# A change to a kernel

A Trainium2 kernel in Tile. Each change is traced through the code before it is run; then its result is given, and at the end why.

## The inputs

From the reference program:

~~~python
kernel_name = 'mk_gnn_ffn_d1_gnn_r8_b8a4d5'
~~~

The reference program's inputs, by name, type and shape:

~~~text
x: float32 [1250, 768]
src: int32 [41250]
dst: int32 [41250]
L0_gnn_W1: float32 [768, 768]
L0_gnn_att_src1: float32 [768]
L0_gnn_att_dst1: float32 [768]
L0_gnn_b1: float32 [768]
L0_gnn_W2: float32 [768, 768]
L0_gnn_att_src2: float32 [768]
L0_gnn_att_dst2: float32 [768]
L0_gnn_b2: float32 [768]
L0_ffn_Wqkv: float32 [768, 2304]
L0_ffn_Wproj: float32 [768, 768]
L0_ffn_Wrouter: float32 [768, 8]
L0_ffn_W1: float32 [8, 768, 384]
L0_ffn_W2: float32 [8, 384, 768]
L0_ffn_ln1_g: float32 [768]
L0_ffn_ln1_b: float32 [768]
L0_ffn_ln2_g: float32 [768]
L0_ffn_ln2_b: float32 [768]
~~~

## The kernel

This version passes the check below.

~~~python
from contextlib import ExitStack
import concourse.bass as bass
import concourse.tile as tile
from concourse import mybir
from concourse.bass import ds
from concourse.bass_isa import ReduceOp
from concourse.masks import make_identity
from concourse._compat import with_exitstack
F32 = mybir.dt.float32
F16 = mybir.dt.float16
BF16 = mybir.dt.bfloat16
I32 = mybir.dt.int32
U16 = mybir.dt.uint16
U32 = mybir.dt.uint32
AF = mybir.ActivationFunctionType
ALU = mybir.AluOpType
AX = mybir.AxisListType
PSUM = bass.MemoryType.PSUM
BIG = 1.0e30
SLOPE = 0.2
EPS = 1.0e-5
@with_exitstack
def gnn_ffn_kernel(
    ctx: ExitStack,
    tc: tile.TileContext,
    x: bass.AP,
    src: bass.AP,
    dst: bass.AP,
    gW1: bass.AP,
    ga_src1: bass.AP,
    ga_dst1: bass.AP,
    gb1: bass.AP,
    gW2: bass.AP,
    ga_src2: bass.AP,
    ga_dst2: bass.AP,
    gb2: bass.AP,
    Wqkv: bass.AP,
    Wproj: bass.AP,
    Wrouter: bass.AP,
    W1: bass.AP,
    W2: bass.AP,
    ln1_g: bass.AP,
    ln1_b: bass.AP,
    ln2_g: bass.AP,
    ln2_b: bass.AP,
    out: bass.AP,
):
    nc = tc.nc
    N, D = x.shape
    E = src.shape[0]
    P = 128
    T = 125
    NT = N // T
    DC = D // P
    DH = D // 2
    H, HD = 12, 64
    NE = Wrouter.shape[1]
    FF = W1.shape[2]
    FC = FF // P
    HW = D + 2
    EC = E // T
    EB = 3
    SL = 64
    NP = N // 2
    PG = 25
    PARTS = [(0, 4), (4, 3), (7, 3)]
    PW = 4 * T
    CAP = 512
    REG = 10 * P
    NOWHERE = NE * REG
    assert REG >= N and CAP % P == 0
    assert EC * T == E and EC % EB == 0 and 2 * SL == P and T % PG == 0 and NT % 2 == 0
    assert NT * T == N and DC * P == D and FC * P == FF and DH <= 512
    BANKS = [(c, min(512, N - c)) for c in range(0, N, 512)]
    NCK = len(BANKS)
    CW = -(-N // NCK)
    CHUNKS = [(c, min(CW, N - c)) for c in range(0, N, CW)]
    const = ctx.enter_context(tc.tile_pool(name="const", bufs=1))
    big = ctx.enter_context(tc.tile_pool(name="big", bufs=1))
    small = ctx.enter_context(tc.tile_pool(name="small", bufs=3))
    dram = ctx.enter_context(tc.tile_pool(name="dram", bufs=1, space=bass.MemoryType.DRAM))
    keys = dram.tile([E + SL], F32, name="keys")
    xsd = dram.tile([N, D], F32, name="xsd")
    xd = dram.tile([NE * REG, D], F32, name="xd")
    ods = [dram.tile([CAP, D], F32, name=f"od{e}") for e in range(NE)]
    oo = dram.tile([REG - CAP, D], F32, name="oo")
    gate = ctx.enter_context(tc.tile_pool(name="gate", bufs=1))
    late = ctx.enter_context(ExitStack())
    wpool = late.enter_context(tc.tile_pool(name="w", bufs=1))
    ident = const.tile([P, P], F32, name="ident")
    make_identity(nc, ident)
    eps = const.tile([P, 1], F32, name="eps")
    nc.vector.memset(eps, EPS)
    iota8 = const.tile([T, NE], F32, name="iota8")
    nc.gpsimd.iota(iota8, pattern=[[1, NE]], base=0, channel_multiplier=0,
                   allow_small_or_imprecise_dtypes=True)
    def load_big_weight(w, name):
        t = wpool.tile([P, DC, D], F32, tag="w", name=name)
        nc.sync.dma_start(t, w.rearrange("(c p) f -> p c f", p=P))
        return t
    def ln_stats(row):
        st = small.tile([T, 2, 6], F32, tag="st", name="st")
        for s in range(2):
            nc.vector.bn_stats(st[:, s, :], row[:, s * DH:(s + 1) * DH])
        mv = small.tile([T, 2], F32, tag="mv", name="mv")
        nc.vector.bn_aggr(mv, st.rearrange("p a b -> p (a b)"))
        sd = small.tile([T, 1], F32, tag="sd", name="sd")
        nc.scalar.activation(sd, mv[:, 1:2], AF.Sqrt, bias=eps[:T])
        rstd = small.tile([T, 1], F32, tag="rstd", name="rstd")
        nc.vector.reciprocal(rstd, sd)
        return mv[:, 0:1], rstd
    def ln_apply(o, row, mean, rstd):
        nc.vector.tensor_scalar(o, row, mean, rstd, ALU.subtract, ALU.mult)
    def transpose_rows(psum, row, evict):
        for c0 in range(0, DC, 3):
            pt = psum.tile([P, 4, P], F32, tag="tr", name="ptr")
            for c in range(c0, c0 + 3):
                nc.tensor.transpose(pt[:, c - c0, :T], row[:, c * P:(c + 1) * P], ident[:T, :T])
            evict(c0, 3, pt)
    def affine(xT, t, i):
        def evict(c0, n, pt):
            for c in range(c0, c0 + n):
                nc.scalar.activation(xT[:, c, t * T:(t + 1) * T], pt[:, c - c0, :T], AF.Identity,
                                     scale=lnp[:, i, c:c + 1], bias=lnp[:, i + 1, c:c + 1])
        return evict
    def split_rows(eng, o, i):
        eng.dma_start(o[0:112], i[0:112])
        eng.dma_start(o[112:T], i[112:T])
    lnp = const.tile([P, 4, DC], F32, name="lnp")
    wr = const.tile([P, DC, NE], F32, name="wr")
    st0 = const.tile([T, 2, NT], F32, name="st0")
    with tc.tile_pool(name="cnt", bufs=1) as cpool:
        cnt = cpool.tile([T, NT, N], U16, name="cnt")
        with tc.tile_pool(name="edge", bufs=1) as ep, \
                tc.tile_pool(name="onehot", bufs=2) as op, \
                tc.tile_pool(name="gwork", bufs=2) as gp, \
                tc.tile_pool(name="epc", bufs=2, space=PSUM) as epc, \
                tc.tile_pool(name="gpt0", bufs=2, space=PSUM) as gpt, \
                tc.tile_pool(name="gpo0", bufs=2, space=PSUM) as gpo:
            ri = ep.tile([T, 2, EC], I32, name="ri")
            nc.sync.dma_start(ri[:, 0, :], dst.rearrange("(p e) -> p e", p=T))
            nc.scalar.dma_start(ri[:, 1, :], src.rearrange("(p e) -> p e", p=T))
            gw = load_big_weight(gW1, "gw1")
            rf = ep.tile([T, 2, EC], F32, name="rf")
            nc.vector.tensor_copy(rf, ri)
            key = ep.tile([T, EC], F32, name="key")
            nc.vector.scalar_tensor_tensor(key, rf[:, 0, :], float(N), rf[:, 1, :], op0=ALU.mult, op1=ALU.add)
            tail = ep.tile([1, SL], F32, name="tail")
            nc.vector.memset(tail, 2.0 * N * N)
            nc.scalar.dma_start(keys[E:E + SL].rearrange("(o e) -> o e", o=1), tail)
            nc.sync.dma_start(keys[0:E].rearrange("(p e) -> p e", p=T), key)
            ones = ep.tile([P, EC], F32, name="ones")
            nc.gpsimd.memset(ones, 1.0)
            node = ep.tile([T, NT], F32, name="node")
            nc.gpsimd.iota(node, pattern=[[T, NT]], base=0, channel_multiplier=1,
                           allow_small_or_imprecise_dtypes=True)
            nc.vector.tensor_scalar(node, node, float(N), None, ALU.mult)
            iota = ep.tile([P, N], F16, name="iota")
            nc.gpsimd.iota(iota, pattern=[[1, N]], base=0, channel_multiplier=0,
                           allow_small_or_imprecise_dtypes=True)
            lane = ep.tile([P, P, PG], BF16, name="lane")
            nc.gpsimd.iota(lane, pattern=[[1, P], [0, PG]], base=0, channel_multiplier=0,
                           allow_small_or_imprecise_dtypes=True)
            upto = ep.tile([P, NT], BF16, name="upto")
            nc.gpsimd.iota(upto, pattern=[[1, NT]], base=1, channel_multiplier=0,
                           allow_small_or_imprecise_dtypes=True)
            ohj = ep.tile([P, NP, 2, NT], BF16, name="ohj")
            nc.gpsimd.memset(ohj, 0.0)
            pf = gpt.tile([P, 4, P], F32, tag="tr", name="pf")
            nc.tensor.transpose(pf[:T, 0, :T], key[:, 0:1].to_broadcast([T, T]), ident[:T, :T])
            heads = ep.tile([T, T], F32, name="heads")
            nc.vector.tensor_copy(heads, pf[:T, 0, :T])
            junk = ep.tile([T, EC], F32, name="junk")
            row = ep.tile([T, NT], F32, name="row")
            for t in range(NT):
                nc.vector.scalar_tensor_tensor(junk[:, :T], heads, node[:, t:t + 1], ones[:T, :T],
                                               op0=ALU.is_lt, op1=ALU.mult, accum_out=row[:, t:t + 1])
            nc.vector.tensor_scalar(row, row, -1.0, 0.0, ALU.add, ALU.max)
            at = ep.tile([T, 2, NT], I32, name="at0")
            nc.vector.tensor_copy(at[:, 0, :], row)
            place = ep.tile([T, NT], F32, name="place")
            for t in range(NT):
                kr = op.tile([T, EC], F32, tag="kr", name="kr", bufs=3)
                nc.gpsimd.indirect_dma_start(
                    out=kr, out_offset=None, in_=keys[0:E].rearrange("(p e) -> p e", p=T),
                    in_offset=bass.IndirectOffsetOnAxis(ap=at[:, 0, t:t + 1], axis=0))
                nc.vector.scalar_tensor_tensor(junk, kr, node[:, t:t + 1], ones[:T, :],
                                               op0=ALU.is_lt, op1=ALU.mult, accum_out=place[:, t:t + 1])
            nc.vector.scalar_tensor_tensor(place, row, float(EC), place, op0=ALU.mult, op1=ALU.add)
            nc.vector.tensor_copy(at[:, 1, :], place)
            win = ep.tile([T, NT, SL], F32, name="win")
            for t in range(NT):
                kw = op.tile([T, SL], F32, tag="kw", name="kw", bufs=3)
                nc.gpsimd.indirect_dma_start(
                    out=kw, out_offset=None, in_=keys.rearrange("(e o) -> e o", o=1),
                    in_offset=bass.IndirectOffsetOnAxis(ap=at[:, 1, t:t + 1], axis=0))
                nc.vector.tensor_scalar(win[:, t, :], kw, node[:, t:t + 1], None, ALU.subtract)
            wf = win.rearrange("p t s -> p (t s)")
            ge = ep.tile([T, NT * SL], F32, name="ge")
            nc.vector.tensor_scalar(ge, wf, 0.0, None, ALU.is_ge)
            found = ep.tile([T, 1], F32, name="found")
            nc.vector.scalar_tensor_tensor(ge, wf, float(N), ge, op0=ALU.is_lt, op1=ALU.mult,
                                           accum_out=found)
            pf = gpt.tile([P, 4, P], F32, tag="tr", name="psum")
            nc.tensor.matmul(pf[:, 0, 0:1], ones[:T, :P], found, start=True, stop=True)
            good = ep.tile([P, 1], F32, name="good")
            nc.vector.tensor_scalar(good, pf[:, 0, 0:1], float(E), None, ALU.is_equal)
            turns = ep.tile([1, 1], I32, name="turns")
            nc.vector.tensor_scalar(turns, good[0:1], -float(EC // EB), float(EC // EB), ALU.mult, ALU.add)
            lt = ep.tile([P, NP], F32, name="lt")
            for u0 in range(0, NT // 2, 4):
                n = min(4, NT // 2 - u0)
                pt = gpt.tile([P, 4, P], F32, tag="tr", name="pl")
                for u in range(u0, u0 + n):
                    nc.tensor.transpose(pt[:, u - u0, :T], win[:, 2 * u:2 * u + 2, :].rearrange("p t s -> p (t s)"),
                                        ident[:T, :T])
                nc.vector.tensor_copy(lt[:, u0 * T:(u0 + n) * T].rearrange("p (u q) -> p u q", q=T), pt[:, :n, :T])
            jf = ep.tile([P, NP], F32, name="jf")
            half = (T - 1) // 2
            nc.vector.tensor_scalar(jf, lt, -float(half), 1.0 / T, ALU.add, ALU.mult)
            nc.vector.tensor_scalar(jf, jf, 12582912.0, -12582912.0, ALU.add, ALU.add)
            pb = ep.tile([P, NP], BF16, name="pb")
            nc.vector.scalar_tensor_tensor(pb, jf, -float(T), lt, op0=ALU.mult, op1=ALU.add)
            jb = ep.tile([P, NP], BF16, name="jb")
            nc.vector.tensor_scalar(jb, jf, 1.0, good, ALU.add, ALU.mult)
            for i in range(2):
                r = slice(i * SL, (i + 1) * SL)
                nc.vector.tensor_tensor(ohj[r, :, i, :], jb[r, :, None].to_broadcast([SL, NP, NT]),
                                        upto[r, None, :].to_broadcast([SL, NP, NT]), ALU.is_equal)
            for g in range(NP // PG):
                oh = op.tile([P, P, PG], BF16, tag="ohp", name="ohp")
                nc.vector.tensor_tensor(oh, pb[:, None, g * PG:(g + 1) * PG].to_broadcast([P, P, PG]),
                                        lane, ALU.is_equal)
                pf = epc.tile([P, 512], F32, tag="pc", name="pc")
                pc = pf[:, :PG * 2 * NT].rearrange("p (q i j) -> p q i j", i=2, j=NT)
                for k in range(PG):
                    nc.tensor.matmul(pc[:, k, :, :].rearrange("p i j -> p (i j)"), oh[:, :, k],
                                     ohj[:, g * PG + k, :, :].rearrange("p i j -> p (i j)"),
                                     start=True, stop=True)
                u, q0 = divmod(g * PG, T)
                o = cnt[:, :, 2 * u * T:2 * (u + 1) * T].rearrange("p j (i q) -> p q i j", i=2)
                nc.scalar.copy(o[:, q0:q0 + PG], pc[:T, :, :, :])
            def evict_to(xT, t, func=None):
                def evict(c0, n, pt):
                    o = xT[:, c0:c0 + n, t * T:(t + 1) * T]
                    if func is not None:
                        nc.scalar.activation(o, pt[:, :n, :T], func)
                    elif c0 == 0:
                        nc.scalar.copy(o, pt[:, :n, :T])
                    else:
                        nc.vector.tensor_copy(o, pt[:, :n, :T])
                return evict
            xT = big.tile([P, DC, N], F32, tag="A", name="xnT")
            for t in range(NT):
                xn = gp.tile([T, D], F32, tag="row", name="xn", bufs=4)
                eng = nc.sync if t % 2 == 0 else nc.scalar
                eng.dma_start(xn, x[t * T:(t + 1) * T, :])
                mean, rstd = ln_stats(xn)
                ln_apply(xn, xn, mean, rstd)
                transpose_rows(gpt, xn, evict_to(xT, t))
            def project(xT, w):
                h = big.tile([T, NT, HW], F32, tag="B", name="h")
                nc.vector.memset(h[:, :, D:D + 1], 1.0)
                for t in range(NT):
                    po = gpo.tile([T, 2, 512], F32, tag="po", name="ph")
                    for s in range(2):
                        for c in range(DC):
                            nc.tensor.matmul(po[:, s, :DH], xT[:, c, t * T:(t + 1) * T],
                                             w[:, c, s * DH:(s + 1) * DH],
                                             start=(c == 0), stop=(c == DC - 1))
                    nc.scalar.copy(h[:, t, :D].rearrange("p (s d) -> p s d", s=2), po[:, :, :DH])
                return h
            h = project(xT, gw)
            times = nc.values_load(turns[0:1, 0:1], min_val=0, max_val=EC // EB)
            with tc.For_i(0, times, 1) as g:
                ohd = op.tile([T, EB, N], BF16, tag="ohd", name="ohd", bufs=1)
                ohs = op.tile([T, EB, N], BF16, tag="ohs", name="ohs", bufs=1)
                for k in range(EB):
                    nc.vector.tensor_scalar(ohd[:, k, :], iota[:T], rf[:, 0, ds(g * EB + k, 1)], None,
                                            ALU.is_equal)
                    nc.vector.tensor_scalar(ohs[:, k, :], iota[:T], rf[:, 1, ds(g * EB + k, 1)], None,
                                            ALU.is_equal)
                for j in range(NT):
                    for c, w in BANKS:
                        pc = gpo.tile([T, 2, 512], F32, tag="po", name="pcs")
                        for k in range(EB):
                            nc.tensor.matmul(pc[:, 0, :w], ohs[:, k, j * T:(j + 1) * T], ohd[:, k, c:c + w],
                                             start=(k == 0), stop=(k == EB - 1))
                        nc.vector.tensor_tensor(cnt[:, j, c:c + w], cnt[:, j, c:c + w], pc[:, 0, :w], ALU.add)
            for t in range(NT):
                d = cnt[:, t, t * T:(t + 1) * T]
                nc.vector.tensor_tensor(d, d, ident[:T, :T], ALU.add)
        with tc.tile_pool(name="gwork", bufs=2) as gp, \
                tc.tile_pool(name="gvec", bufs=1) as gv, \
                tc.tile_pool(name="gpo", bufs=2, space=PSUM) as gpo, \
                tc.tile_pool(name="gpt", bufs=3, space=PSUM) as gpt:
            def columns_to_rows(cols, o):
                for t0 in range(0, NT, 4):
                    n = min(4, NT - t0)
                    pt = gpt.tile([P, 4, P], F32, tag="tr", name="pes")
                    for t in range(t0, t0 + n):
                        nc.tensor.transpose(pt[:T, t - t0, :T], cols[:, t:t + 1].to_broadcast([T, T]),
                                            ident[:T, :T])
                    nc.vector.tensor_copy(o[:, t0 * T:(t0 + n) * T].rearrange("p (a b) -> p a b", b=T),
                                          pt[:T, :n, :T])
            def gat_layer(layer, h, a_src, a_dst, b):
                vec = gv.tile([T, 3, D], F32, tag="vec", name=f"vec{layer}")
                for i, a in enumerate((a_src, a_dst, b)):
                    nc.scalar.dma_start(vec[:, i, :], bass.AP(tensor=a.tensor, offset=a.offset,
                                                              ap=[[0, T], [1, D]]))
                es = gv.tile([T, 2, NT], F32, tag="es", name=f"es{layer}")
                most = gv.tile([T, N], F32, tag="most", name=f"most{layer}")
                for t in range(NT):
                    for i in range(2):
                        scr = gp.tile([T, D], F32, tag="row", name="scr")
                        nc.vector.scalar_tensor_tensor(scr, h[:, t, :D], 1.0, vec[:, i, :],
                                                       op0=ALU.mult, op1=ALU.mult,
                                                       accum_out=es[:, i, t:t + 1])
                    am = gp.tile([T, N], F32, tag="am", name="am")
                    nc.gpsimd.tensor_scalar(am, cnt[:, t, :], 0.0, -BIG, ALU.is_equal, ALU.mult)
                    if t == 0:
                        nc.vector.tensor_scalar(most, am, es[:, 0, t:t + 1], None, ALU.add)
                    else:
                        nc.vector.scalar_tensor_tensor(most, am, es[:, 0, t:t + 1], most,
                                                       op0=ALU.add, op1=ALU.max)
                mx = gv.tile([T, NT], F32, tag="mx", name="mx")
                for t0 in range(0, NT, 4):
                    n = min(4, NT - t0)
                    pt = gpt.tile([P, 4, P], F32, tag="tr", name="pmx")
                    for t in range(t0, t0 + n):
                        nc.tensor.transpose(pt[:T, t - t0, :T], most[:, t * T:(t + 1) * T], ident[:T, :T])
                    nc.vector.tensor_reduce(mx[:, t0:t0 + n], pt[:T, :n, :T], AX.X, ALU.max)
                ed = es[:, 1, :]
                nc.vector.tensor_add(mx, mx, ed)
                nc.vector.scalar_tensor_tensor(mx, mx, SLOPE, mx, op0=ALU.mult, op1=ALU.max)
                cd = gv.tile([T, 3, NT], F32, tag="cd", name="cd")
                nc.vector.tensor_sub(cd[:, 0, :], ed, mx)
                nc.vector.scalar_tensor_tensor(cd[:, 1, :], ed, SLOPE, mx, op0=ALU.mult, op1=ALU.subtract)
                nc.vector.tensor_scalar(cd[:, 2, :], es[:, 0, :], SLOPE, None, ALU.mult)
                rows = gv.tile([T, 2, N], F32, tag="rows", name="rows")
                for i in range(2):
                    columns_to_rows(cd[:, i, :], rows[:, i, :])
                for d0, nd in PARTS:
                    cs = slice(d0 * T, (d0 + nd) * T)
                    ws = []
                    for j in range(NT):
                        e = gp.tile([T, 2, PW], F32, tag="e", name="e")
                        nc.scalar.activation(e[:, 0, :nd * T], rows[:, 0, cs], AF.Exp, bias=es[:, 0, j:j + 1])
                        nc.scalar.activation(e[:, 1, :nd * T], rows[:, 1, cs], AF.Exp, bias=cd[:, 2, j:j + 1])
                        nc.vector.scalar_tensor_tensor(e[:, 0, :nd * T], e[:, 0, :nd * T], 1.0, e[:, 1, :nd * T],
                                                       op0=ALU.min, op1=ALU.max)
                        wt = gp.tile([T, PW], F32, tag="wt", name="wt", bufs=14)
                        nc.vector.scalar_tensor_tensor(wt[:, :nd * T], e[:, 0, :nd * T], 1.0, cnt[:, j, cs],
                                                       op0=ALU.min, op1=ALU.mult)
                        ws.append(wt)
                    for d in range(d0, d0 + nd):
                        po = gpo.tile([T, 2, 512], F32, tag="po", name="pagg")
                        for s in range(2):
                            for j in range(NT):
                                nc.tensor.matmul(po[:, s, :DH + s], ws[j][:, (d - d0) * T:(d - d0 + 1) * T],
                                                 h[:, j, s * DH:(s + 1) * DH + s],
                                                 start=(j == 0), stop=(j == NT - 1))
                        rz = small.tile([T, 1], F32, tag="rz", name="rz")
                        nc.vector.reciprocal(rz, po[:, 1, DH:DH + 1])
                        o = gp.tile([T, D], F32, tag="row", name="o")
                        nc.vector.scalar_tensor_tensor(
                            o.rearrange("p (s d) -> p s d", s=2), po[:, :, :DH], rz,
                            vec[:, 2, :].rearrange("p (s d) -> p s d", s=2), op0=ALU.mult, op1=ALU.add)
                        yield d, o
            x1T = None
            for t, o in gat_layer(1, h, ga_src1, ga_dst1, gb1):
                if t == 0:
                    x1T = big.tile([P, DC, N], F32, tag="A", name="x1T")
                    gw = load_big_weight(gW2, "gw2")
                transpose_rows(gpt, o, evict_to(x1T, t, AF.Relu))
            h = project(x1T, gw)
            for i, a in enumerate((ln1_g, ln1_b, ln2_g, ln2_b)):
                nc.scalar.dma_start(lnp[:, i, :], a.rearrange("(c p) -> p c", p=P))
            nc.scalar.dma_start(wr, Wrouter.rearrange("(c p) e -> p c e", p=P))
            for t, o in gat_layer(2, h, ga_src2, ga_dst2, gb2):
                if t == 0:
                    yT = big.tile([P, DC, N], F32, tag="A", name="yT")
                    wv = wpool.tile([P, DC, D], F32, tag="w", name="wv")
                    nc.sync.dma_start(wv, Wqkv[:, 2 * D:3 * D].rearrange("(c p) f -> p c f", p=P))
                xr = gp.tile([T, D], F32, tag="xr", name="xres")
                nc.sync.dma_start(xr, x[t * T:(t + 1) * T, :])
                nc.vector.tensor_add(xr, xr, o)
                nc.scalar.dma_start(xsd[t * T:(t + 1) * T, :], xr)
                mean, rstd = ln_stats(xr)
                nc.vector.tensor_copy(st0[:, 0, t:t + 1], mean)
                nc.vector.tensor_copy(st0[:, 1, t:t + 1], rstd)
                y = gp.tile([T, D], F32, tag="row", name="y")
                ln_apply(y, xr, mean, rstd)
                mean, rstd = ln_stats(y)
                ln_apply(y, y, mean, rstd)
                transpose_rows(gpt, y, affine(yT, t, 0))
    attn = late.enter_context(tc.tile_pool(name="attn", bufs=1))
    aT = attn.tile([P, DC, N], F32, name="aT")
    with tc.tile_pool(name="att", bufs=2) as ap, \
            tc.tile_pool(name="aps", bufs=2, space=PSUM) as aps, \
            tc.tile_pool(name="apm", bufs=1, space=PSUM) as apm, \
            tc.tile_pool(name="apa", bufs=1, space=PSUM) as apa:
        heads = [slice(i * HD, (i + 1) * HD) for i in range(2)]
        BW = 105
        NB = 4
        NS = 9
        def pair_psum(name):
            return aps.tile([P, 2, 512], F32, tag="s", name=name)
        zero = ap.tile([P, D], F32, name="zero", bufs=1)
        nc.gpsimd.memset(zero, 0.0)
        for e in range(NE):
            nc.gpsimd.dma_start(xd[e * REG:(e + 1) * REG, :].rearrange("(p r) d -> p r d", p=P),
                                zero[:, None, :].to_broadcast([P, REG // P, D]))
        v = big.tile([T, NT, D], F32, tag="B", name="v")
        for t in range(NT):
            pv = pair_psum("pv")
            for s in range(2):
                for c in range(DC):
                    nc.tensor.matmul(pv[:T, s, :DH], yT[:, c, t * T:(t + 1) * T],
                                     wv[:, c, s * DH:(s + 1) * DH],
                                     start=(c == 0), stop=(c == DC - 1))
            nc.scalar.copy(v[:, t, :].rearrange("p (s d) -> p s d", s=2), pv[:T, :, :DH])
        wp = load_big_weight(Wproj, "wp")
        onesf = ap.tile([T, HD], F32, name="onesf", bufs=1)
        nc.vector.memset(onesf, 1.0)
        def queries_keys(p):
            wqk = ap.tile([P, DC, 2, P], F32, tag="wqk", name="wqk", bufs=1)
            for i in range(2):
                nc.sync.dma_start(wqk[:, :, i, :], Wqkv[:, i * D + p * P:i * D + (p + 1) * P].rearrange(
                    "(c p) f -> p c f", p=P))
            qk = ap.tile([P, 2, N], F32, tag="qk", name="qk")
            yield qk
            for c0, w in CHUNKS:
                pq = pair_psum("pq")
                for i in range(2):
                    for c in range(DC):
                        nc.tensor.matmul(pq[:, i, :w], wqk[:, c, i, :], yT[:, c, c0:c0 + w],
                                         start=(c == 0), stop=(c == DC - 1))
                    if i == 1:
                        nc.scalar.mul(qk[:, 0, c0:c0 + w], pq[:, 0, :w], HD ** -0.5)
                        nc.vector.tensor_copy(qk[:, 1, c0:c0 + w], pq[:, 1, :w])
                    yield None
        class Unit:
            def __init__(self, p, k, qk):
                self.p, self.qk = p, qk
                self.c0, self.w = CHUNKS[k]
                self.starts = [min(b * BW, self.w - BW) for b in range(NB)]
                self.s = []
            def scores(self, j):
                w = self.w
                st = pair_psum("st")
                for i, r in enumerate(heads):
                    nc.tensor.matmul(st[:T, i, :w], self.qk[r, 1, j * T:(j + 1) * T],
                                     self.qk[r, 0, self.c0:self.c0 + w], start=True, stop=True)
                s = ap.tile([T, 2, CW], F32, tag="sT", name="sT", bufs=14)
                nc.scalar.copy(s[:, :, :w], st[:T, :, :w])
                self.s.append(s)
                if j == 1:
                    self.most = ap.tile([T, 2, CW], F32, tag="most", name="most")
                if j > 0:
                    prev = self.s[0] if j == 1 else self.most
                    nc.vector.tensor_tensor(self.most[:, :, :w], prev[:, :, :w], st[:T, :, :w], ALU.max)
            def top(self):
                pt = pair_psum("ptop").rearrange("p i (b k) -> p i b k", b=NB)
                for i in range(2):
                    for b, q in enumerate(self.starts):
                        nc.tensor.transpose(pt[:BW, i, b, :T], self.most[:, i, q:q + BW], ident[:T, :T])
                self.m = small.tile([BW, 2, NB], F32, tag="m", name="m")
                nc.vector.tensor_reduce(self.m, pt[:BW, :, :, :T], AX.X, ALU.max)
            def row(self):
                self.mb = apm.tile([P, 2, 512], F32, tag="mb", name="mb")
                for i in range(2):
                    for b, q in enumerate(self.starts):
                        nc.tensor.transpose(self.mb[:T, i, q:q + BW], self.m[:, i, b:b + 1].to_broadcast([BW, T]),
                                            ident[:BW, :BW])
            def weights(self, j):
                w, s = self.w, self.s[j]
                nc.vector.tensor_tensor(s[:, :, :w], s[:, :, :w], self.mb[:T, :, :w], ALU.subtract)
                nc.scalar.activation(s[:, :, :w], s[:, :, :w], AF.Exp)
                if j == 1:
                    self.acc = ap.tile([T, 2, CW], F32, tag="acc", name="acc")
                if 0 < j < NS:
                    prev = self.s[0] if j == 1 else self.acc
                    nc.gpsimd.tensor_tensor(self.acc[:, :, :w], prev[:, :, :w], s[:, :, :w], ALU.add)
            def values(self, j):
                w, s = self.w, self.s[j]
                if j == 0:
                    self.pav = apa.tile([P, 512], F32, tag="pav", name="pav")
                    self.pz = apa.tile([P, 512], F32, tag="pz", name="pz")
                for i, r in enumerate(heads):
                    hd0 = (2 * self.p + i) * HD
                    nc.tensor.matmul(self.pav[r, :w], v[:, j, hd0:hd0 + HD], s[:, i, :w],
                                     start=(j == 0), stop=(j == NT - 1))
                if j >= NS:
                    self.sums(s, j == NS, False)
                if j == NT - 1:
                    self.sums(self.acc, False, True)
            def sums(self, t, start, stop):
                for i, r in enumerate(heads):
                    nc.tensor.matmul(self.pz[r, :self.w], onesf, t[:, i, :self.w], start=start, stop=stop)
            def divide(self):
                rz = ap.tile([P, CW], F32, tag="rz", name="rz", bufs=1)
                nc.vector.reciprocal(rz[:, :self.w], self.pz[:, :self.w])
                nc.vector.tensor_tensor(aT[:, self.p, self.c0:self.c0 + self.w], self.pav[:, :self.w],
                                        rz[:, :self.w], ALU.mult)
        def go(steps):
            if steps is not None:
                next(steps, None)
        steps = queries_keys(0)
        qks = [next(steps)]
        for _ in steps:
            pass
        units = [(p, k) for p in range(DC) for k in range(NCK)]
        u = Unit(0, 0, qks[0])
        for j in range(NT):
            u.scores(j)
        steps = None
        for n, (p, k) in enumerate(units):
            if k == 0:
                steps = None
                if p + 1 < DC:
                    steps = queries_keys(p + 1)
                    qks.append(next(steps))
            u.top()
            go(steps)
            u.row()
            u.weights(0)
            go(steps)
            nxt = Unit(*units[n + 1], qks[units[n + 1][0]]) if n + 1 < len(units) else None
            for j in range(NT):
                if nxt is not None:
                    nxt.scores(j)
                if j + 1 < NT:
                    u.weights(j + 1)
                u.values(j)
            u.divide()
            u = nxt
    top = gate.tile([T, NT, 8], F32, name="top")
    atf = gate.tile([T, 2, NT], F32, name="atf")
    rank = gate.tile([T, 2, NT], F32, name="rank")
    slot = gate.tile([P, NT, 2], I32, name="slot")
    more = gate.tile([1, 1], I32, name="more")
    ones = gate.tile([T, T], F32, name="ones")
    before = gate.tile([T, T], F32, name="before")
    nc.vector.memset(ones, 1.0)
    nc.gpsimd.memset(slot, NOWHERE)
    nc.gpsimd.iota(before, pattern=[[1, T]], base=0, channel_multiplier=-1,
                   allow_small_or_imprecise_dtypes=True)
    nc.vector.tensor_scalar(before, before, 0.0, None, ALU.is_gt)
    xs = big.tile([T, NT, D], F32, tag="A", name="xs")
    first_w = big.tile([P, 2 * DC * FF], F32, tag="B", name="first_w")
    def load_expert(w, w1s, w2s):
        w1 = w[:, :DC * FF].rearrange("p (c f) -> p c f", c=DC)
        w2 = w[:, DC * FF:].rearrange("p (c f) -> p c f", c=FC)
        nc.sync.dma_start(w1, w1s)
        nc.sync.dma_start(w2, w2s)
        return w1, w2
    def expert(e):
        return W1[e].rearrange("(c p) f -> p c f", p=P), W2[e].rearrange("(c p) f -> p c f", p=P)
    with tc.tile_pool(name="proj", bufs=3, reuse_waits="tile") as pp, \
            tc.tile_pool(name="ppo", bufs=2, space=PSUM) as ppo, \
            tc.tile_pool(name="ppt", bufs=2, space=PSUM) as ppt, \
            tc.tile_pool(name="ppl", bufs=2, space=PSUM) as ppl:
        for t in range(NT):
            split_rows(nc.sync if t % 2 == 0 else nc.scalar, xs[:, t, :], xsd[t * T:(t + 1) * T, :])
        w = load_expert(first_w, *expert(0))
        normed = [pp.tile([P, D], F32, tag=f"yn{i}", name=f"yn{i}", bufs=1) for i in range(3)]
        for yn in normed:
            nc.gpsimd.memset(yn[96:P], 0.0)
        def product(t):
            po = ppo.tile([T, 2, 512], F32, tag="po", name="po")
            for s in range(2):
                for c in range(DC):
                    nc.tensor.matmul(po[:, s, :DH], aT[:, c, t * T:(t + 1) * T],
                                     wp[:, c, s * DH:(s + 1) * DH],
                                     start=(c == 0), stop=(c == DC - 1))
            y2 = pp.tile([T, D], F32, tag="y2", name="y2")
            ln_apply(y2, xs[:, t, :], st0[:, 0, t:t + 1], st0[:, 1, t:t + 1])
            o = y2.rearrange("p (s d) -> p s d", s=2)
            nc.vector.tensor_tensor(o, o, po[:, :, :DH], ALU.add)
            mean, rstd = ln_stats(y2)
            yn = normed[t % len(normed)]
            ln_apply(yn[:T], y2, mean, rstd)
            nc.vector.tensor_add(xs[:, t, :], xs[:, t, :], y2)
            return yn
        seen = None
        def route(t, yn, seen):
            fT = pp.tile([P, DC, T], F32, tag="fT", name="fT", bufs=2)
            transpose_rows(ppt, yn[:T], affine(fT, 0, 2))
            pl = ppl.tile([P, 512], F32, tag="pl", name="pl")
            for c in range(DC):
                nc.tensor.matmul(pl[:T, :NE], fT[:, c, :], wr[:, c, :],
                                 start=(c == 0), stop=(c == DC - 1))
            lg = small.tile([T, NE], F32, tag="lg", name="lg")
            nc.vector.tensor_copy(lg, pl[:T, :NE])
            nc.vector.max(top[:, t, :], lg)
            at = small.tile([T, 8], U32, tag="at", name="at")
            nc.vector.max_index(at, top[:, t, :], lg)
            nc.vector.tensor_copy(atf[:, :, t], at[:, 0:2])
            oh = small.tile([T, 2, NE], F32, tag="oh", name="oh")
            for i in range(2):
                nc.vector.tensor_scalar(oh[:, i, :], iota8, atf[:, i, t:t + 1], None, ALU.is_equal)
            both = small.tile([T, NE], F32, tag="both", name="both")
            nc.vector.tensor_add(both, oh[:, 0, :], oh[:, 1, :])
            pr = ppl.tile([P, 512], F32, tag="pl", name="prk")
            nc.tensor.matmul(pr[:T, :NE], before, both, start=True, stop=(t == 0))
            if t > 0:
                nc.tensor.matmul(pr[:T, :NE], ones, seen, start=False, stop=True)
            new = small.tile([T, NE], F32, tag="seen", name="seen")
            if t == 0:
                nc.vector.tensor_copy(new, both)
            else:
                nc.vector.tensor_add(new, seen, both)
            for i in range(2):
                nc.vector.scalar_tensor_tensor(oh[:, i, :], oh[:, i, :], 1.0, pr[:T, :NE],
                                               op0=ALU.mult, op1=ALU.mult, accum_out=rank[:, i, t:t + 1])
            nc.vector.scalar_tensor_tensor(slot[:T, t, :], atf[:, :, t], float(REG), rank[:, :, t],
                                           op0=ALU.mult, op1=ALU.add)
            for i in range(2):
                nc.gpsimd.indirect_dma_start(
                    out=xd, out_offset=bass.IndirectOffsetOnAxis(ap=slot[:, t, i:i + 1], axis=0),
                    in_=yn, in_offset=None, bounds_check=NE * REG - 1, oob_is_err=False)
            return new
        yns = [product(0)]
        for t in range(NT):
            if t + 1 < NT:
                yns.append(product(t + 1))
            seen = route(t, yns[t], seen)
        pn = ppl.tile([P, 512], F32, tag="pl", name="pn")
        nc.tensor.matmul(pn[:T, :NE], ones, seen, start=True, stop=True)
        most = small.tile([T, 1], F32, tag="mostn", name="mostn")
        nc.vector.tensor_reduce(most, pn[:T, :NE], AX.X, ALU.max)
        nc.vector.tensor_scalar(most, most, float(CAP), float(NE), ALU.is_gt, ALU.mult)
        nc.vector.tensor_copy(more, most[0:1])
    late.close()
    NS = CAP // P
    with tc.tile_pool(name="moe", bufs=2, reuse_waits="tile") as mp, \
            tc.tile_pool(name="gates", bufs=1, reuse_waits="tile") as gt, \
            tc.tile_pool(name="mpt", bufs=2, space=PSUM) as mpt, \
            tc.tile_pool(name="mph", bufs=2, space=PSUM) as mph, \
            tc.tile_pool(name="mpo", bufs=2, space=PSUM) as mpo:
        def fetch(rows, n):
            xr = []
            for s in range(n):
                r = mp.tile([P, D], F32, tag="xr", name="xr", bufs=6)
                nc.sync.dma_start(r, rows[s * P:(s + 1) * P, :])
                xr.append(r)
            return xr
        def turn(xr):
            n = len(xr)
            xT = mp.tile([P, DC, CAP], F32, tag="xT", name="xT")
            for c in range(DC):
                pt = mpt.tile([P, 512], F32, tag="pt", name="pt")
                for s in range(n):
                    nc.tensor.transpose(pt[:, s * P:(s + 1) * P], xr[s][:, c * P:(c + 1) * P], ident)
                if c % 2 == 0:
                    nc.scalar.activation(xT[:, c, :n * P], pt[:, :n * P], AF.Identity,
                                         scale=lnp[:, 2, c:c + 1], bias=lnp[:, 3, c:c + 1])
                else:
                    nc.vector.tensor_scalar(xT[:, c, :n * P], pt[:, :n * P], lnp[:, 2, c:c + 1],
                                            lnp[:, 3, c:c + 1], ALU.mult, ALU.add)
            return xT
        def first(w1, xT, n):
            hT = mp.tile([P, FC, CAP], F32, tag="hT", name="hT")
            for f in range(FC):
                ph = mph.tile([P, 512], F32, tag="ph", name="phe")
                for c in range(DC):
                    nc.tensor.matmul(ph[:, :n * P], w1[:, c, f * P:(f + 1) * P], xT[:, c, :n * P],
                                     start=(c == 0), stop=(c == DC - 1))
                nc.scalar.activation(hT[:, f, :n * P], ph[:, :n * P], AF.Gelu)
            return hT
        def second(w2, hT, n, rows):
            for s in range(n):
                po = mpo.tile([P, 2, 512], F32, tag="po", name="poe")
                for d in range(2):
                    for f in range(FC):
                        nc.tensor.matmul(po[:, d, :DH], hT[:, f, s * P:(s + 1) * P],
                                         w2[:, f, d * DH:(d + 1) * DH],
                                         start=(f == 0), stop=(f == FC - 1))
                ot = mp.tile([P, D], F32, tag="ot", name="ot", bufs=4)
                nc.scalar.copy(ot.rearrange("p (s d) -> p s d", s=2), po[:, :, :DH])
                nc.scalar.dma_start(rows[s * P:(s + 1) * P, :], ot)
        backs = [gt.tile([P, D], F32, name=f"back{t}") for t in range(NT)]
        def collect(t, rows, index, weight):
            nc.gpsimd.indirect_dma_start(
                out=backs[t], out_offset=None, in_=rows,
                in_offset=bass.IndirectOffsetOnAxis(ap=index, axis=0),
                bounds_check=rows.shape[0] - 1, oob_is_err=False)
            nc.vector.scalar_tensor_tensor(xs[:, t, :], backs[t][:T], weight, xs[:, t, :],
                                           op0=ALU.mult, op1=ALU.add)
        xr = fetch(xd[0:CAP, :], NS)
        for t in range(NT):
            nc.gpsimd.memset(backs[t], 0.0)
        pr = gt.tile([T, 2, NT], F32, name="pr")
        nc.vector.tensor_sub(pr[:, 1, :], top[:, :, 1], top[:, :, 0])
        nc.scalar.activation(pr[:, 1, :], pr[:, 1, :], AF.Exp)
        nc.vector.tensor_scalar_add(pr[:, 0, :], pr[:, 1, :], 1.0)
        nc.vector.reciprocal(pr[:, 0, :], pr[:, 0, :])
        nc.vector.tensor_mul(pr[:, 1, :], pr[:, 1, :], pr[:, 0, :])
        fits = gt.tile([T, 2, NT], F32, name="fits")
        nc.vector.tensor_scalar(fits, rank, float(CAP), None, ALU.is_lt)
        here = gt.tile([T, 2, NT], F32, name="here")
        part = gt.tile([T, 2, NT], F32, name="part")
        place = gt.tile([T, 2, NT], F32, name="place")
        def find(e, inside, index, weight):
            nc.vector.tensor_scalar(here, atf, e, None, ALU.is_equal)
            nc.vector.tensor_tensor(part, here, fits, ALU.mult)
            if not inside:
                nc.vector.tensor_sub(part, here, part)
            nc.vector.tensor_scalar(place, rank, -float(NOWHERE) - (0.0 if inside else float(CAP)), None, ALU.add)
            nc.vector.tensor_tensor(here, part, place, ALU.mult)
            nc.vector.scalar_tensor_tensor(index, here[:, 0, :], float(NOWHERE), here[:, 1, :],
                                           op0=ALU.add, op1=ALU.add)
            nc.vector.tensor_tensor(part, part, pr, ALU.mult)
            nc.vector.tensor_add(weight, part[:, 0, :], part[:, 1, :])
        index = gt.tile([P, NE + 1, NT], I32, name="index")
        weight = gt.tile([T, NE + 1, NT], F32, name="weight")
        nc.gpsimd.memset(index, NOWHERE)
        turn_no = gt.tile([T, 1], F32, name="turn_no")
        nc.vector.memset(turn_no, 0.0)
        over = nc.values_load(more[0:1, 0:1], min_val=0, max_val=NE)
        with tc.For_i(0, over, 1) as e:
            w1, w2 = load_expert(mp.tile([P, 2 * DC * FF], F32, tag="w", name="wo"),
                                 W1[ds(e, 1)].rearrange("o (c p) f -> p (o c) f", p=P),
                                 W2[ds(e, 1)].rearrange("o (c p) f -> p (o c) f", p=P))
            for r0 in range(CAP, REG, P):
                xo = mp.tile([P, D], F32, tag="xo", name="xo")
                nc.sync.dma_start(xo, xd[ds(e * REG + r0, P), :])
                hT = first(w1, turn([xo]), 1)
                second(w2, hT, 1, oo[r0 - CAP:r0 - CAP + P, :])
            find(turn_no, False, index[:T, NE, :], weight[:, NE, :])
            for t in range(NT):
                collect(t, oo, index[:, NE, t:t + 1], weight[:, NE, t:t + 1])
            nc.vector.tensor_scalar(turn_no, turn_no, 1.0, None, ALU.add)
        xT = turn(xr)
        for e in range(NE):
            w1, w2 = w
            hT = first(w1, xT, NS)
            find(float(e), True, index[:T, e, :], weight[:, e, :])
            if e + 1 < NE:
                w = load_expert(mp.tile([P, 2 * DC * FF], F32, tag="w", name="we"), *expert(e + 1))
                xr = fetch(xd[(e + 1) * REG:(e + 1) * REG + CAP, :], NS)
                xT = turn(xr)
            if e > 0:
                for t in range(NT):
                    collect(t, ods[e - 1], index[:, e - 1, t:t + 1], weight[:, e - 1, t:t + 1])
            second(w2, hT, NS, ods[e])
            if e == NE - 1:
                for t in range(NT):
                    collect(t, ods[e], index[:, e, t:t + 1], weight[:, e, t:t + 1])
                    split_rows(nc.sync if t % 2 == 0 else nc.scalar, out[t * T:(t + 1) * T, :], xs[:, t, :])
_INS = ['x', 'src', 'dst', 'L0_gnn_W1', 'L0_gnn_att_src1', 'L0_gnn_att_dst1', 'L0_gnn_b1',
        'L0_gnn_W2', 'L0_gnn_att_src2', 'L0_gnn_att_dst2', 'L0_gnn_b2', 'L0_ffn_Wqkv',
        'L0_ffn_Wproj', 'L0_ffn_Wrouter', 'L0_ffn_W1', 'L0_ffn_W2', 'L0_ffn_ln1_g',
        'L0_ffn_ln1_b', 'L0_ffn_ln2_g', 'L0_ffn_ln2_b']
_OUTS = [((1250, 768), 'float32')]
def kernel(**inputs):
    import numpy as _np
    import concourse.bacc as _bacc
    import concourse.tile as _tile
    from concourse import mybir as _mybir
    from concourse.bass_utils import run_bass_kernel_spmd as _run
    nc = _bacc.Bacc("TRN2", target_bir_lowering=False, num_devices=1)
    arrays, args = {}, []
    for name in _INS:
        a = _np.ascontiguousarray(inputs[name])
        arrays[f"in_{name}_dram"] = a
        args.append(nc.dram_tensor(f"in_{name}_dram", a.shape, _mybir.dt.from_np(a.dtype), kind="ExternalInput").ap())
    for i, (shape, dtype) in enumerate(_OUTS):
        dt = _mybir.dt.from_np(_np.dtype(dtype))
        args.append(nc.dram_tensor(f"out_{i}_dram", shape, dt, kind="ExternalOutput").ap())
    with _tile.TileContext(nc) as tc:
        gnn_ffn_kernel(tc, *args)
    r = _run(nc, [arrays], core_ids=[0])
    got = tuple(r.results[0][f"out_{i}_dram"] for i in range(len(_OUTS)))
    return got[0]
~~~

## The check

Each version is built for the chip and then run in the instruction-level simulator with its race detector on. The run must end, and the outputs must be finite and agree with the reference within bounds. A version can fail by a data race, a semaphore race, a deadlock, NaN or inf, wrong values, a read of memory that it has not written, or a refusal by the build. The simulator fills memory that was never written with NaN and refuses most reads of bytes that still belong to an earlier tile. Tile gives a tile its slot at its first write; tiles of one tag take their slots in the order in which the code first writes them, while other ready work may be reordered; a deadlock over slots is found when the kernel is built.

## Change 1, to the kernel above

~~~diff
--- before.py
+++ after.py
@@ -403,7 +403,6 @@
         heads = [slice(i * HD, (i + 1) * HD) for i in range(2)]
         BW = 105
         NB = 4
-        NS = 9
         def pair_psum(name):
             return aps.tile([P, 2, 512], F32, tag="s", name=name)
         zero = ap.tile([P, D], F32, name="zero", bufs=1)
@@ -431,15 +430,16 @@
             qk = ap.tile([P, 2, N], F32, tag="qk", name="qk")
             yield qk
             for c0, w in CHUNKS:
-                pq = pair_psum("pq")
-                for i in range(2):
+                for i in (1, 0):
+                    pq = apa.tile([P, 512], F32, tag="pz", name="pq")
                     for c in range(DC):
-                        nc.tensor.matmul(pq[:, i, :w], wqk[:, c, i, :], yT[:, c, c0:c0 + w],
+                        nc.tensor.matmul(pq[:, :w], wqk[:, c, i, :], yT[:, c, c0:c0 + w],
                                          start=(c == 0), stop=(c == DC - 1))
-                    if i == 1:
-                        nc.scalar.mul(qk[:, 0, c0:c0 + w], pq[:, 0, :w], HD ** -0.5)
-                        nc.vector.tensor_copy(qk[:, 1, c0:c0 + w], pq[:, 1, :w])
-                    yield None
+                        if c == DC - 1 and i == 0:
+                            nc.scalar.mul(qk[:, 0, c0:c0 + w], pq[:, :w], HD ** -0.5)
+                        elif c == DC - 1:
+                            nc.vector.tensor_copy(qk[:, 1, c0:c0 + w], pq[:, :w])
+                        yield None
         class Unit:
             def __init__(self, p, k, qk):
                 self.p, self.qk = p, qk
@@ -479,32 +479,27 @@
                 nc.scalar.activation(s[:, :, :w], s[:, :, :w], AF.Exp)
                 if j == 1:
                     self.acc = ap.tile([T, 2, CW], F32, tag="acc", name="acc")
-                if 0 < j < NS:
+                if j > 0:
                     prev = self.s[0] if j == 1 else self.acc
                     nc.gpsimd.tensor_tensor(self.acc[:, :, :w], prev[:, :, :w], s[:, :, :w], ALU.add)
             def values(self, j):
                 w, s = self.w, self.s[j]
                 if j == 0:
                     self.pav = apa.tile([P, 512], F32, tag="pav", name="pav")
-                    self.pz = apa.tile([P, 512], F32, tag="pz", name="pz")
                 for i, r in enumerate(heads):
                     hd0 = (2 * self.p + i) * HD
                     nc.tensor.matmul(self.pav[r, :w], v[:, j, hd0:hd0 + HD], s[:, i, :w],
                                      start=(j == 0), stop=(j == NT - 1))
-                if j >= NS:
-                    self.sums(s, j == NS, False)
-                if j == NT - 1:
-                    self.sums(self.acc, False, True)
-            def sums(self, t, start, stop):
+            def divide(self):
+                w = self.w
+                pz = apa.tile([P, 512], F32, tag="pz", name="pz")
                 for i, r in enumerate(heads):
-                    nc.tensor.matmul(self.pz[r, :self.w], onesf, t[:, i, :self.w], start=start, stop=stop)
-            def divide(self):
+                    nc.tensor.matmul(pz[r, :w], onesf, self.acc[:, i, :w], start=True, stop=True)
                 rz = ap.tile([P, CW], F32, tag="rz", name="rz", bufs=1)
-                nc.vector.reciprocal(rz[:, :self.w], self.pz[:, :self.w])
-                nc.vector.tensor_tensor(aT[:, self.p, self.c0:self.c0 + self.w], self.pav[:, :self.w],
-                                        rz[:, :self.w], ALU.mult)
-        def go(steps):
-            if steps is not None:
+                nc.vector.reciprocal(rz[:, :w], pz[:, :w])
+                nc.vector.tensor_tensor(aT[:, self.p, self.c0:self.c0 + w], self.pav[:, :w], rz[:, :w], ALU.mult)
+        def go(steps, n):
+            for _ in range(n if steps is not None else 0):
                 next(steps, None)
         steps = queries_keys(0)
         qks = [next(steps)]
@@ -514,27 +509,34 @@
         u = Unit(0, 0, qks[0])
         for j in range(NT):
             u.scores(j)
-        steps = None
+        steps = last = None
         for n, (p, k) in enumerate(units):
             if k == 0:
                 steps = None
                 if p + 1 < DC:
                     steps = queries_keys(p + 1)
                     qks.append(next(steps))
-            u.top()
-            go(steps)
-            u.row()
-            u.weights(0)
-            go(steps)
-            nxt = Unit(*units[n + 1], qks[units[n + 1][0]]) if n + 1 < len(units) else None
-            for j in range(NT):
-                if nxt is not None:
-                    nxt.scores(j)
-                if j + 1 < NT:
-                    u.weights(j + 1)
-                u.values(j)
-            u.divide()
-            u = nxt
+            with tc.manual_schedule(engines={mybir.EngineType.PE}):
+                u.top()
+                if last is not None:
+                    last.divide()
+                go(steps, DC)
+                u.row()
+                u.weights(0)
+                u.weights(1)
+                nxt = Unit(*units[n + 1], qks[units[n + 1][0]]) if n + 1 < len(units) else None
+                for j in range(0, NT, 2):
+                    for i in range(2):
+                        if nxt is not None:
+                            nxt.scores(j + i)
+                    for i in range(2):
+                        if j + i + 2 < NT:
+                            u.weights(j + i + 2)
+                    for i in range(2):
+                        u.values(j + i)
+                    go(steps, 2 if 0 < j < NT - 2 else 0)
+            last, u = u, nxt
+        last.divide()
     top = gate.tile([T, NT, 8], F32, name="top")
     atf = gate.tile([T, 2, NT], F32, name="atf")
     rank = gate.tile([T, 2, NT], F32, name="rank")
~~~

### Trace

1. Hunks in order.
- `NS = 9` removed from the attention block.
- `queries_keys`: `pq` leaves tag "s" of `aps` (2 banks, bufs 2) for tag "pz" of `apa` (1 bank, bufs 1). Key goes first, then query, with a yield after every matmul.
- `weights`: `acc` sums every j > 0.
- `values`: `pz` and `sums` removed.
- `divide`: makes its own "pz" tile, one start/stop matmul per head from `acc`.
- `go(steps, n)` takes n steps.
- Main loop: inside `tc.manual_schedule(engines={PE})`. `divide` is put off to the next unit, j goes in pairs, and a final `last.divide()` follows.

2. Numbers. N=1250, T=125, NT=10, DC=6, NCK=3, CW=417, CHUNKS widths 417, 417, 416, 18 units. PSUM: "s" 2×2 banks, "mb" 2, "pav" 1, "pz" 1, total 8, as before, since `pq` [P,512] f32 fits the "pz" size. No SBUF tile is added. The later `NS = CAP // P` is set before its uses in the MoE block, and no attention line uses `NS` any more.

3. Generator count. One chunk has 2×DC = 12 yields, one pair 36. Per unit, `go(steps, DC)` gives 6. `0 < j < NT - 2` holds for j = 2, 4, 6, which gives 2 each, 6 in all. That is 12 per unit and 36 over three units. The eviction is written before the yield at `c == DC - 1`, so step 36 includes the last `nc.scalar.mul`, and no work of the generator is left out.

4. Is `qk` of pair p+1 written before it is read in code order? In unit (p,2), `nxt` is (p+1,0), and `scores(j)` reads keys `qk[r,1,j*T:(j+1)*T]` for all 1250 columns and queries 0:417. The keys of chunk 2 (834:1250) come from `go(steps, DC)` at the top of (p,2), because `i in (1, 0)` puts keys first. That is before `nxt.scores(0)`. The queries of chunk 0 were written in (p,0). Those of chunk 1 were written in (p,1) and are read during (p+1,0). Those of chunk 2 finish at j=6 of (p,2) and are read during (p+1,1). Every read has its writer earlier.

5. Tag "pz", one slot, order of first writes in a unit n ≥ 1: `pz` of `last.divide()`, then `pq` key (6 matmuls, `tensor_copy`), then `pq` query (matmuls at j=2, 4, 6, `scalar.mul` at j=6), then the next unit's `pz`. The query tile is made only when the generator resumes at j=2, after the key copy. Each tile's last reader is written before the next tile's first write, so the slot passes in code order. `pz` is freed by `reciprocal`, which needs only `pz` and slot "rz", freed by the previous multiply. In unit 0, `last` is None and the prologue has emptied `queries_keys(0)`. For p=5, `steps` is None and `go` runs zero steps.

6. Accumulation left open across other matmuls. The query group has `start=True` at j=2 and `stop` at j=6, with `scores` and `values` between. The Trainium skill, "PSUM — Partial Sum Buffer", states that a first matmul clears written-bits only over its own bank and the quadrants it writes. The matmuls in between go to "s" and "pav" banks, and nothing else holds "pz" in that span (step 5). In `divide`, head 0 writes partitions 0:64 and head 1 64:128, in different quadrants, each start and stop. All 128 partitions of `pz[:, :w]` are written before `reciprocal` reads them.

7. Tag "pav", one slot, now held into the next unit. `last.divide()` reads `last.pav` at the top of unit n; the new `pav` is first written in `u.values(0)` later in the same unit. Does the multiply wait on anything behind `values(0)` on PE? It needs the two `pz` matmuls, which stand before, and `last.acc`, finished by GpSimd in unit n−1. No cycle.

8. Tag "acc", bufs 2. `last.acc` is read by `divide`; `u.acc` is first written in `u.weights(1)`, after that. At most two are live. The sum is s0+s1 at j=1, then up to s9: `weights(j+i+2)` covers 2..9 for j = 0..6, and j=8 has none. This equals the earlier total of acc(0..8) plus s9. `self.s[0]` is read by `weights(1)` before `values(0)`.

9. Tag "sT", bufs 14, under fixed PE order. At the start of a unit, u holds 10 slots.
- j=0: `nxt.scores(0,1)` gives 12, then `values(0,1)` free two.
- j=2: 12 again, then two freed.
- j=8: nxt holds 8 and u holds 2, plus 2 gives 12.
The peak is 12, under 14. Even with late frees, nxt's tile 4 (j=4) needs only one slot of u.s0..s3, whose readers are at j=0 and j=2, earlier on PE.

10. Tag "s", bufs 2. The order is `ptop`, `st` j=0, `st` j=1, and so on. `st` j=0 is freed by `scalar.copy` alone; the others also by the DVE max into `most`. `st` j=1 needs the `ptop` slot, freed by `tensor_reduce`, which depends only on the `top` transposes. With `pq` gone from this tag the pressure falls.

11. Tags "most" (bufs 2) and "mb" (bufs 1). `u.most` is last read in `u.top()`, before `nxt.scores(1)` writes the next one. `mb` is last read in `weights(9)` at j=6, and the next `row()` comes in the following unit. Each slot wait points at an instruction earlier in code order, so a schedule in code order exists for every engine.

12. Tags "qk" (bufs 2) and "wqk" (bufs 1). `qk(p+1)` is first written in (p,0) and takes the slot of `qk(p−1)`, last read by scores for (p−1,2) during (p−1,1). The `wqk(p+1)` DMA waits on the last matmul of `wqk(p)`, at j=6 of (p−1,2); its first reader is `go` in (p,0), later on PE.

13. Operands and banks. `scalar.mul` and `tensor_copy` read different `pq` tiles, one engine each, with Tile ordering the slot reuse. The multiply in `divide` has one PSUM input, `pav`, with `rz` in SBUF. GpSimd's add touches SBUF only. `aT` for unit 17 is written by the final `last.divide()`, so all 18 blocks are covered.

14. The body of `tc.manual_schedule` is not printed. By its argument it concerns PE order, and steps 5 to 12 hold with PE in code order. The verdict rests on the printed lines.

15. Weighing. No fault was found in counts, slots, written-bits or values. The riskiest new access is `nxt.scores` in unit (p,2) reading the chunk 2 keys, closed by `for i in (1, 0)` with `go(steps, DC)` before the j loop. Next is the shared single "pz" slot, closed by the 6+2+2+2 count that ends each group before `last.divide()`. The forecast is a pass, with the unprinted scheduling call as the remaining doubt.

Verdict before the run: it passes the check (chance of passing: 82 in 100).

### Result

The version passed the check. It also gave the right result on a Trainium2 chip.

## Why change 1 passed

A near version read memory that it had not written, or went out of bounds:

~~~text
RuntimeError: Attempt to read data for sbuf tensor qk_3674 (id: 493) accessed memory that's potentially conflicting with
  - wt_3141 (line 352, id: 423)
~~~

From that version to this one:

~~~diff
--- before.py
+++ after.py
@@ -431,5 +431,5 @@
             yield qk
             for c0, w in CHUNKS:
-                for i in range(2):
+                for i in (1, 0):
                     pq = apa.tile([P, 512], F32, tag="pz", name="pq")
                     for c in range(DC):
@@ -517,22 +517,23 @@
                     steps = queries_keys(p + 1)
                     qks.append(next(steps))
-            u.top()
-            if last is not None:
-                last.divide()
-            go(steps, DC)
-            u.row()
-            u.weights(0)
-            u.weights(1)
-            nxt = Unit(*units[n + 1], qks[units[n + 1][0]]) if n + 1 < len(units) else None
-            for j in range(0, NT, 2):
-                for i in range(2):
-                    if nxt is not None:
-                        nxt.scores(j + i)
-                for i in range(2):
-                    if j + i + 2 < NT:
-                        u.weights(j + i + 2)
-                for i in range(2):
-                    u.values(j + i)
-                go(steps, 2 if 0 < j < NT - 2 else 0)
+            with tc.manual_schedule(engines={mybir.EngineType.PE}):
+                u.top()
+                if last is not None:
+                    last.divide()
+                go(steps, DC)
+                u.row()
+                u.weights(0)
+                u.weights(1)
+                nxt = Unit(*units[n + 1], qks[units[n + 1][0]]) if n + 1 < len(units) else None
+                for j in range(0, NT, 2):
+                    for i in range(2):
+                        if nxt is not None:
+                            nxt.scores(j + i)
+                    for i in range(2):
+                        if j + i + 2 < NT:
+                            u.weights(j + i + 2)
+                    for i in range(2):
+                        u.values(j + i)
+                    go(steps, 2 if 0 < j < NT - 2 else 0)
             last, u = u, nxt
         last.divide()
~~~

The tightest spot is `nxt.scores(j + i)` in unit (p,2), where `nxt` is (p+1,0). It reads keys `self.qk[r, 1, j * T:(j + 1) * T]` while the generator still builds chunk 2, columns 834:1250. The rule comes from the code and the message: the bytes of a tile that a matmul reads must be written earlier in code order than that read. With `for i in (1, 0)`, `go(steps, DC)` spends its 6 steps on the keys, and the `tensor_copy` comes before the sixth yield, ahead of the loop.

The near version had `for i in range(2)`. Those 6 steps made the queries, and the keys finished only in the `go` at the end of j=6 (2+2+2). That trip first runs `nxt.scores(6)` and `nxt.scores(7)`, reading key columns 750:875 and 875:1000; from 834 on these were unwritten. The message names `qk_3674` conflicting with `wt_3141`, an earlier tile of the GAT stage. It does not name the instruction, but the read is likely `scores(6)` in unit (0,2), on pair 1's `qk`, whose slot no `qk` had filled before. On a chip (not run) the matmul would take stale bytes as keys.

The original kernel held the same read; its two `go(steps)` calls finished the whole chunk before the j loop.

The trace in hindsight. The forecast was right. Step 4 decided it: it placed the chunk 2 keys in `go(steps, DC)`, before any `nxt.scores` of unit (p,2), through `for i in (1, 0)`. Step 15 named that line as closing the riskiest read, and the near version's failure confirms it. Step 14 declined to guess at the unprinted `tc.manual_schedule`; the build and the run settle that doubt, and also the single "pz" slot of steps 5 and 6.

To carry over. When a generator that fills a tile is spread over a loop in counted steps, count the steps up to each eviction and set the columns written so far against the columns each interleaved reader takes on that trip, above all for the last chunk.
